# A change to a kernel

A Trainium2 kernel in Tile for eight cores. Each change is traced through the code before it is run; then its result is given, and at the end why.

## The inputs

From the reference program:

~~~python
kernel_name = 'mk_adaln_d1_jaxref_r4_a8c630'
_drawn_inputs = setup_float32
def setup_float32(seed: int=0):
    np.random.seed(seed)
    _w = jnp.asarray
    def _L0_attn_setup():
        import jax, jax.numpy as jnp
        import numpy as np
        B, S, DIM = (2, 512, 256)
        H, DH = (16, 64)
        WIN = 128
        key = jax.random.key(0)
        k1, k2, k3 = jax.random.split(key, 3)
        x = jax.random.normal(k1, (B, S, DIM), dtype=jnp.float32)
        Wqkv = jax.random.normal(k2, (DIM, 3 * H * DH), dtype=jnp.float32) * DIM ** (-0.5)
        Wout = jax.random.normal(k3, (H * DH, DIM), dtype=jnp.float32) * (H * DH) ** (-0.5)
        return {'x': x, 'Wqkv': Wqkv, 'Wout': Wout}
    _L0_attn_in = _L0_attn_setup()
    def _L0_ffn_setup():
        import math
        import jax, jax.numpy as jnp
        import numpy as np
        B, L, D, FF, E, K = (4, 512, 256, 1024, 8, 2)
        CAPACITY_FACTOR = 1.25
        T = B * L
        CAP = math.ceil(CAPACITY_FACTOR * T * K / E)
        key = jax.random.key(0)
        ks = jax.random.split(key, 7)
        return {'h': jax.random.normal(ks[0], (B, L, D), dtype=jnp.float32), 'gate_w': 0.02 * jax.random.normal(ks[1], (E, D), dtype=jnp.float32), 'gate_b': jnp.zeros((E,), dtype=jnp.float32), 'W1': 0.02 * jax.random.normal(ks[2], (E, D, FF), dtype=jnp.float32), 'b1': jnp.zeros((E, FF), dtype=jnp.float32), 'W2': 0.02 * jax.random.normal(ks[3], (E, FF, D), dtype=jnp.float32), 'b2': jnp.zeros((E, D), dtype=jnp.float32)}
    _L0_ffn_in = _L0_ffn_setup()
    _L0_c = _w((lambda *s: np.random.randn(*s).astype(np.float32) * 0.05)(2, 256))
    _L0_wmod = _w((lambda *s: np.random.randn(*s).astype(np.float32) * 0.05)(256, 6 * 256) * 256 ** (-0.5))
    _d = {'L0_attn_x': _L0_attn_in['x'], 'L0_attn_Wqkv': _L0_attn_in['Wqkv'], 'L0_attn_Wout': _L0_attn_in['Wout'], 'L0_ffn_gate_w': _L0_ffn_in['gate_w'], 'L0_ffn_gate_b': _L0_ffn_in['gate_b'], 'L0_ffn_W1': _L0_ffn_in['W1'], 'L0_ffn_b1': _L0_ffn_in['b1'], 'L0_ffn_W2': _L0_ffn_in['W2'], 'L0_ffn_b2': _L0_ffn_in['b2'], 'L0_c': _L0_c, 'L0_wmod': _L0_wmod}
    _x0 = _d['L0_attn_x']
    _d['L0_attn_x'] = jax.random.normal(jax.random.fold_in(jax.random.key(0), 1), (2, 2048, 256), dtype=_x0.dtype)
    del _x0
    return _d
def setup_float32(seed=0):
    import zlib
    import numpy as np
    out = dict(_drawn_inputs(seed))
    spreads = {'L0_ffn_gate_b': (0.0, 0.8), 'L0_ffn_b1': (0.0, 0.8), 'L0_ffn_b2': (0.0, 0.8)}
    factors = {'L0_ffn_gate_w': 5.811, 'L0_ffn_W1': 7.522, 'L0_ffn_W2': 6.024}
    for name, (base, spread) in spreads.items():
        noise = np.random.default_rng([zlib.crc32(name.encode()), seed]).standard_normal(out[name].shape)
        drawn = base * np.exp(spread * noise) if base else spread * noise
        out[name] = jnp.asarray(drawn.astype(out[name].dtype))
    for name, factor in factors.items():
        out[name] = (out[name] * factor).astype(out[name].dtype)
    return out
def setup_inputs():
    return {k: jnp.asarray(v).astype(jnp.bfloat16) for k, v in setup_float32(0).items()}
~~~

## The kernel

This version passes the check below. Parts that the changes do not touch are left out, as marked.

~~~python
import concourse.bass as bass
import concourse.tile as tile
from concourse import mybir
BF = mybir.dt.bfloat16
HF = mybir.dt.float16
F32 = mybir.dt.float32
U32 = mybir.dt.uint32
I32 = mybir.dt.int32
ACTF = mybir.ActivationFunctionType
ALU = mybir.AluOpType
AX = mybir.AxisListType
ENG = mybir.EngineType
# ... lines 13 to 19 left out
def kernel(tc, ins, outs):
# ... lines 21 to 24 left out
    W1, b1, W2, b2 = ins["L0_ffn_W1"], ins["L0_ffn_b1"], ins["L0_ffn_W2"], ins["L0_ffn_b2"]
# ... lines 26 to 29 left out
    with tc.sbuf_pool(name="const", bufs=1) as cp, tc.sbuf_pool(name="work", bufs=2) as wp, \
            tc.psum_pool(name="ps", bufs=1) as pp:
        bufs = {"s": 3, "a": 4, "acc": 1}
        def psum(tag, shape, dt, name):
            return pp.tile(shape, dt, name=name, tag=tag, bufs=bufs[tag])
        nc.scalar.preload_act_table_set("natural_log_exp_and_others")
        x_sb = cp.tile([128, 5, 256], BF, name="x_sb")
# ... lines 37 to 41 left out
        cT = cp.tile([128, 2], BF, name="cT")
        nc.scalar.dma_start(out=cT[:], in_=c[0, :].rearrange("(k p) -> p k", p=128))
        wmod_sb = cp.tile([128, 2, 1536], BF, name="wmod_sb")
        wmod_r = wmod[:, :].rearrange("(k p) e -> p k e", p=128)
        nc.scalar.dma_start(out=wmod_sb[:, :, 0:512], in_=wmod_r[:, :, 0:512])
        wqkv_sb = cp.tile([128, 2, 3072], BF, name="wqkv_sb")
# ... lines 48 to 51 left out
        wout_sb = cp.tile([128, 8, 256], BF, name="wout_sb")
        nc.sync.dma_start(out=wout_sb[:], in_=Wout[:, :].rearrange("(k p) e -> p k e", p=128))
        gw8 = cp.tile([8, 256], BF, name="gw8")
        nc.sync.dma_start(out=gw8[:], in_=gate_w[:, :])
        gbias = cp.tile([128, 8], BF, name="gbias")
# ... lines 57 to 65 stand in the diff
            nc.sync.dma_start(out=w1_sb[:, e], in_=W1[e].rearrange("(k p) f -> p k f", p=128))
            nc.sync.dma_start(out=w2_sb[:, e], in_=W2[e].rearrange("(k p) d -> p k d", p=128))
        order = tc.manual_schedule(engines={ENG.PE, ENG.DVE, ENG.Activation, ENG.Pool})
        order.__enter__()
        wz = cp.tile([128, 512], BF, name="wz")
# ... lines 71 to 80 left out
        nc.gpsimd.affine_select(out=ident[:], in_=ones_f[:], compare_op=ALU.is_equal, fill=0.0, base=0,
                                pattern=[[-1, 128]], channel_multiplier=1)
        ones_b = cp.tile([128, 128], BF, name="ones_b")
        nc.vector.memset(ones_b[:], 1.0)
        tri_b = cp.tile([128, 128], BF, name="tri_b")
        nc.gpsimd.affine_select(out=tri_b[:], in_=ones_b[:], compare_op=ALU.is_ge, fill=0.0, base=0,
# ... lines 87 to 107 left out
        nc.vector.tensor_scalar(out=fmask[:], in0=flag[:], scalar1=-1.0, scalar2=1e30, op0=ALU.add, op1=ALU.mult)
# ... lines 109 to 116 left out
        ident_b = cp.tile([128, 128], BF, name="ident_b")
        nc.vector.tensor_copy(ident_b[:], ident[:])
        ce = cp.tile([128, 2], F32, name="ce")
        nc.scalar.activation(out=ce[:], in_=cT[:], func=ACTF.Exp, scale=-1.0)
        nc.vector.tensor_scalar(out=ce[:], in0=ce[:], scalar1=1.0, scalar2=None, op0=ALU.add)
        nc.vector.reciprocal(out=ce[:], in_=ce[:])
        sc = cp.tile([128, 2], F32, name="sc")
        nc.vector.tensor_tensor(out=sc[:], in0=cT[:], in1=ce[:], op=ALU.mult)
# ... lines 125 to 139 left out
        side = ["a"]
# ... lines 141 to 144 left out
        def gate(g, m):
            shape = list(m.shape)
            sg = wp.tile(shape, F32, name="sg%d" % shape[1], bufs=1)
            nc.vector.tensor_scalar(out=sg[:], in0=m, scalar1=0.0, scalar2=2.0, op0=ALU.is_ge, op1=ALU.mult)
            yield
            mag = wp.tile(shape, F32, name="mag%d" % shape[1], bufs=1)
            nc.vector.scalar_tensor_tensor(out=mag[:], in0=sg[:], scalar=-1.0, in1=m, op0=ALU.add, op1=ALU.mult)
            yield
            nc.vector.tensor_scalar(out=mag[:], in0=mag[:], scalar1=0.25, scalar2=None, op0=ALU.max)
            yield
            nc.vector.scalar_tensor_tensor(out=g, in0=sg[:], scalar=-1.0, in1=mag[:], op0=ALU.add, op1=ALU.mult)
            yield
# ... lines 157 to 165 left out
        def ln1(blocks, between=lambda: None):
# ... lines 167 to 183 left out
            nc.scalar.activation(out=h_n[:, last, :], in_=x_sb[:, last, :], func=ACTF.Identity, scale=rs1[:, last - lo:last - lo + 1],
                                 bias=nmr[:, 0:1])
# ... lines 186 to 205 left out
        def emit(g, n=1000):
            for _ in range(n):
                if next(g, "end") == "end":
                    return
# ... lines 210 to 218 left out
        def v_half(j, hf):
            yield "psum"
            ps = psum(side[0], [128, 512], F32, "vps")
            for k in range(2):
                nc.tensor.matmul(ps[:], lhsT=hT[:, k, j * 128:(j + 1) * 128],
                                 rhs=wqkv_sb[:, k, 2048 + hf * 512:2048 + (hf + 1) * 512], start=(k == 0), stop=(k == 1))
            yield
            dst = v_sb[:, j, hf * 8:hf * 8 + 8, 0:64]
            src = ps[:].rearrange("p (h d) -> p h d", d=64)
            if j == 0 and hf == 0:
                nc.vector.tensor_scalar(out=dst, in0=src, scalar1=flag[:, 0:1], scalar2=None, op0=ALU.mult)
            elif j == 0:
                nc.scalar.activation(out=dst, in_=src, func=ACTF.Identity, scale=flag[:, 0:1])
            elif hf == 0:
                nc.vector.tensor_copy(dst, src)
            else:
                nc.scalar.copy(out=dst, in_=src)
            yield
        def qk_pair(hf, p):
            q0 = 256 * hf
            ps = psum("a", [128, 512], F32, "qps")
# ... lines 240 to 244 left out
            ps = psum("a", [128, 512], F32, "kps")
# ... lines 246 to 292 left out
        def sums_in_range(hf):
# ... lines 294 to 300 left out
            ps = psum("a", [1, 32], F32, "okp")
            nc.tensor.matmul(ps[:], lhsT=one_c[:], rhs=eq[:], start=True, stop=True)
            yield
            ok = wp.tile([1, 1], I32, name="ok")
            nc.vector.tensor_reduce(out=ok[:], in_=ps[:], op=ALU.min, axis=AX.X)
# ... lines 306 to 308 left out
        def attend_safe(hf, acc):
            bank, bank2 = [psum("s", [128, 512], F32, "bank%d" % i) for i in range(2)]
            ss = wp.tile([128, 512], F32, name="ss", tag="ohw", bufs=1)
            ptt = wp.tile([128, 512], HF, name="ptt", tag="ohw2", bufs=1)
            o = wp.tile([128, 2, 128], F32, name="so", tag="yb", bufs=1)
            col = wp.tile([128, 4], F32, name="col", bufs=1)
            mx, rc = col[:, 0:2], col[:, 2:4]
            nc.tensor.matmul(acc[:].rearrange("p a b -> p (a b)"), lhsT=wz[:, 0:128], rhs=wz[:], start=True, stop=True)
            qp = wp.tile([128, 256], HF, name="qp", bufs=1)
            kp = wp.tile([128, 384], HF, name="kp", bufs=1)
            vp = wp.tile([128, 3, 130], HF, name="vp", bufs=1)
            wo = wp.tile([128, 256], HF, name="wo", bufs=1)
            with tc.For_i(0, 8) as p:
# ... lines 322 to 325 left out
                for i in range(2):
# ... lines 327 to 334 left out
                    if kb == 0:
                        nc.vector.tensor_scalar(out=s3[:, :, 0:128], in0=s3[:, :, 0:128], scalar1=fmask[:, 0:1], scalar2=None, op0=ALU.add)
                    for base, sgn in ((-1, 1), (128, -1)):
                        nc.gpsimd.affine_select(out=s3, in_=s3, compare_op=ALU.is_ge, fill=-1e30, base=base,
                                                pattern=[[0, 2], [sgn, 256]], channel_multiplier=-sgn)
                    nc.vector.tensor_reduce(out=mx, in_=s3, op=ALU.max, axis=AX.X)
                    nc.vector.tensor_scalar(out=mx, in0=mx, scalar1=-0.125, scalar2=None, op0=ALU.mult)
                    for h in range(2):
                        nc.scalar.activation(out=s3[:, h, :], in_=s3[:, h, :], func=ACTF.Exp, scale=0.125, bias=mx[:, h:h + 1])
# ... lines 344 to 351 left out
                    nc.vector.reciprocal(out=rc.unsqueeze(2), in_=av[:, :, 64:65])
                    nc.vector.tensor_tensor(out=o[:, i, :].rearrange("p (h d) -> p h d", h=2), in0=av[:, :, 0:64],
                                            in1=rc.unsqueeze(2).to_broadcast([128, 2, 64]), op=ALU.mult)
# ... lines 355 to 358 left out
                    nc.tensor.matmul(acc[:, i, :], lhsT=ptt[:, i * 128:(i + 1) * 128], rhs=wo[:],
                                     start=False, stop=True, skip_group_check=True)
        gwm = cp.tile([128, 2, 8], F32, name="gwm")
        cstB = cp.tile([128, 8], F32, name="cstB")
# ... lines 363 to 368 stand in the diff
        ga_b = cp.tile([128, 256], F32, name="ga_b")
        def prep_ga():
            yield "psum"
            yield from mod_cols(4, 12)
            nc.vector.tensor_scalar(out=cb1[:], in0=modT[:, 4, :], scalar1=1.0, scalar2=None, op0=ALU.add)
            yield "psum"
            gp = psum(side[0], [128, 512], F32, "gp")
            mod_rows(gp, 0, 2)
            mod_rows(gp, 1, 4)
            yield
            nc.vector.tensor_scalar(out=cbR[:], in0=gp[:, 256:512], scalar1=1.0, scalar2=None, op0=ALU.add)
            yield
            yield from gate(ga_b[:], gp[:, 0:256])
        def prep_sb():
            yield "psum"
            gp = psum(side[0], [128, 512], F32, "gp")
            mod_rows(gp, 0, 3)
            yield
            nc.vector.tensor_copy(sbR[:], gp[:, 0:256])
# ... lines 388 to 397 stand in the diff
            nc.vector.tensor_copy(sbB[:], sb.unsqueeze(2).to_broadcast([128, 2, 128]))
            yield "psum"
            ps = psum(side[0], [128, 256], BF, "gwp")
            for k in range(2):
                nc.tensor.transpose(ps[:, k * 8:(k + 1) * 8], gw8[:, k * 128:(k + 1) * 128], ident_b[0:8, 0:8])
            nc.tensor.transpose(ps[:, 128:256], b1n[:], ident_b[:])
            yield
            nc.vector.tensor_copy(gwTf[:].rearrange("p a b -> p (a b)"), ps[:, 0:16])
            yield
            nc.vector.tensor_copy(b1f[:].rearrange("p a b -> p (a b)"), ps[:, 128:192])
            yield
            for k in range(2):
                nc.vector.tensor_scalar(out=gwm[:, k, :], in0=gwTf[:, k, :], scalar1=cb1[:, k:k + 1], scalar2=None, op0=ALU.mult)
            yield "psum"
            ps2 = psum(side[0], [128, 512], F32, "cstp")
            for k in range(2):
                nc.tensor.matmul(ps2[:, 0:8], lhsT=sbB[:, k, :], rhs=gwTf[:, k, :], start=(k == 0), stop=(k == 1))
            for k in range(2):
                nc.tensor.matmul(ps2[:, 8:16], lhsT=ones_f[:], rhs=gwm[:, k, :], start=(k == 0), stop=(k == 1))
            yield
            nc.vector.tensor_tensor(out=cstB[:], in0=ps2[:, 0:8], in1=gbias[:], op=ALU.add)
            nc.vector.tensor_copy(sumB[:], ps2[:, 8:16])
            yield
        x1 = cp.tile([128, 4, 256], F32, name="x1")
        mv2 = cp.tile([128, 4, 2], F32, name="mv2")
        rs2 = cp.tile([128, 4], F32, name="rs2")
        mb2 = cp.tile([128, 4], F32, name="mb2")
        h2b = cp.tile([128, 4, 256], BF, name="h2b")
        lg = cp.tile([128, 4, 8], F32, name="lg")
        def post(hf, acc):
            bl = slice(2 * hf, 2 * hf + 2)
            for i in range(2):
                nc.vector.tensor_tensor(out=x1[:, 2 * hf + i, :], in0=acc[:, i, :], in1=x_sb[:, 1 + 2 * hf + i, :], op=ALU.add)
                yield
            st = wp.tile([128, 2, 6], F32, name="st")
            for i in range(2):
                nc.vector.bn_stats(out=st[:, i, :], in_=x1[:, 2 * hf + i, :])
# ... lines 435 to 439 left out
            for i in range(2):
                for k in range(2):
                    nc.tensor.transpose(tq[:, (2 * i + k) * 128:(2 * i + k + 1) * 128], x1[:, 2 * hf + i, k * 128:(k + 1) * 128], ident[:])
            yield
            nc.scalar.activation(out=rs2[:, bl], in_=mv2[:, bl, 1], func=ACTF.Ln, bias=eps_t[:, 0:1])
            x1T = wp.tile([128, 512], F32, name="x1T", bufs=1)
            nc.scalar.copy(out=x1T[:], in_=tq[:])
            yield
            nc.scalar.activation(out=rs2[:, bl], in_=rs2[:, bl], func=ACTF.Exp, scale=-0.5)
# ... lines 449 to 455 left out
            nc.vector.scalar_tensor_tensor(out=mb2[:, bl], in0=mv2[:, bl, 0], scalar=-1.0, in1=rs2[:, bl], op0=ALU.mult, op1=ALU.mult)
            cs = wp.tile([128, 2, 8], F32, name="cs")
            for i in range(2):
                nc.vector.scalar_tensor_tensor(out=cs[:, i, :], in0=sumB[:], scalar=mb2[:, 2 * hf + i:2 * hf + i + 1], in1=cstB[:], op0=ALU.mult, op1=ALU.add)
            yield
            for i in range(2):
# ... lines 462 to 476 stand in the diff
            yield
        m8 = cp.tile([128, 4, 8], F32, name="m8")
        ix = cp.tile([128, 4, 8], U32, name="ix")
        oh = cp.tile([128, 4, 3, 8], BF, name="oh")
        slot = cp.tile([128, 4, 2], F32, name="slot")
        prb = cp.tile([128, 4, 2], F32, name="prb")
# ... lines 483 to 488 left out
        done = set()
        def routing(hf):
# ... lines 491 to 497 left out
            nc.vector.tensor_tensor(out=oh[:, bl, 0:2, :], in0=ix[:, bl, 0:2].unsqueeze(3).to_broadcast([128, 2, 2, 8]),
                                    in1=iota8[:].unsqueeze(1).unsqueeze(1).to_broadcast([128, 2, 2, 8]), op=ALU.is_equal)
            yield
            nc.vector.tensor_tensor(out=oh[:, bl, 2, :], in0=oh[:, bl, 0, :], in1=oh[:, bl, 1, :], op=ALU.add)
            yield "psum"
            ps = psum("a", [128, 512], F32, "cps")
            f = lambda i: oh[:, 2 * hf + i].rearrange("p c e -> p (c e)")
            nc.tensor.matmul(ps[:, 48:72], lhsT=ones_b[:], rhs=f(0), start=True, stop=False)
            nc.tensor.matmul(ps[:, 48:72], lhsT=ones_b[:], rhs=f(1), start=False, stop=True)
            nc.tensor.matmul(ps[:, 0:24], lhsT=tri_b[:], rhs=f(0), start=True, stop=True)
            nc.tensor.matmul(ps[:, 24:48], lhsT=ones_b[:], rhs=f(0), start=True, stop=False)
            nc.tensor.matmul(ps[:, 24:48], lhsT=tri_b[:], rhs=f(1), start=False, stop=True)
            yield
            cc = cc_[hf]
            nc.vector.tensor_copy(cc[:].rearrange("p i f -> p (i f)"), ps[:, 0:72])
            yield
            n_e = cc[:, 2, 16:24]
            inc = incs[hf] = wp.tile([128, 8], F32, name="inc")
            if hf == 0:
                nc.vector.tensor_scalar(out=nb[0][:, 0, :], in0=n_e, scalar1=1.0, scalar2=None, op0=ALU.max)
# ... lines 518 to 523 stand in the diff
            else:
                nr = wp.tile([128, 8], F32, name="nr", bufs=1)
                m = 8 - E0
                nc.vector.tensor_copy(nr[:, 0:m], n_e[:, E0:8])
                nc.vector.tensor_copy(nr[:, m:8], n_e[:, 0:E0])
                nc.vector.scalar_tensor_tensor(out=nb[1][:, 0, :], in0=n_e, scalar=1.0, in1=n0m[:], op0=ALU.max, op1=ALU.add)
                yield
                nc.vector.tensor_tensor_scan(out=inc[:], data0=nr[:], data1=zero8[:], initial=0.0, op0=ALU.add, op1=ALU.add)
                nc.vector.tensor_tensor(out=nb[1][:, 1, E0:8], in0=inc[:, 0:m], in1=nr[:, 0:m], op=ALU.subtract)
                nc.vector.tensor_tensor(out=nb[1][:, 1, 0:E0], in0=inc[:, m:8], in1=nr[:, m:8], op=ALU.subtract)
                done.add(1)
            yield
        def places(hf):
            bl = slice(2 * hf, 2 * hf + 2)
            cc, inc = cc_[hf], incs[hf]
            nc.vector.tensor_copy(inc[:], nb[hf][:, 1, :])
            yield
            sl = wp.tile([128, 2, 8], F32, name="sl")
            nc.vector.tensor_tensor(out=sl[:], in0=cc[:, 0:2, 16:24], in1=inc[:].unsqueeze(1).to_broadcast([128, 2, 8]), op=ALU.add)
            yield
            sl2 = wp.tile([128, 2, 2, 8], F32, name="sl2")
            nc.vector.tensor_tensor(out=sl2[:], in0=sl[:].unsqueeze(2).to_broadcast([128, 2, 2, 8]), in1=oh[:, bl, 0:2, :], op=ALU.mult)
            yield
            nc.vector.tensor_reduce(out=slot[:, bl, :], in_=sl2[:], op=ALU.add, axis=AX.X)
            yield
        def probs():
            ex = wp.tile([128, 4, 8], F32, name="ex", bufs=1)
            nc.vector.tensor_tensor(out=ex[:], in0=m8[:], in1=m8[:, :, 0:1].to_broadcast([128, 4, 8]), op=ALU.subtract)
            yield
            nc.scalar.activation(out=ex[:], in_=ex[:], func=ACTF.Exp)
            yield
            yield
            se = wp.tile([128, 4, 1], F32, name="se", bufs=1)
            nc.vector.tensor_reduce(out=se[:], in_=ex[:], op=ALU.add, axis=AX.X)
            yield
            nc.vector.reciprocal(out=se[:], in_=se[:])
            yield
            nc.vector.tensor_tensor(out=prb[:], in0=ex[:, :, 0:2], in1=se[:].to_broadcast([128, 4, 2]), op=ALU.mult)
            yield
        ybT = [cp.tile([128, 2, 768], BF, name="ybT%d" % h) for h in range(2)]
# ... lines 564 to 576 left out
        chain = []
        waiting = []
        def fill(psum_ok=True):
            if waiting and not psum_ok:
                return
            waiting.clear()
            while chain:
                try:
                    if next(chain[0]):
                        waiting.append(1)
                    return
                except StopIteration:
                    chain.pop(0)
        late = {}
        jobs = [(0, e) for e in range(E0)] + [(2, e) for e in range(E0, 8)] + [(1, e) for e in range(E0)]
        G = len(jobs)
        class Experts:
# ... lines 594 to 597 left out
            def load(self, hf):
                self.posr[hf] = wp.tile([128, 2, 8], F32, name="posr%d" % hf, bufs=1)
                oh2 = oh[:, 2 * hf:2 * hf + 2, 2, :]
                if hf == 0:
                    nc.vector.tensor_tensor(out=self.posr[0][:], in0=cc_[0][:, 0:2, 16:24], in1=oh2, op=ALU.mult)
                else:
                    p1 = wp.tile([128, 2, 8], F32, name="posq", bufs=1)
                    nc.vector.tensor_tensor(out=p1[:], in0=cc_[1][:, 0:2, 16:24], in1=n0m[:].unsqueeze(1).to_broadcast([128, 2, 8]), op=ALU.add)
                    nc.vector.tensor_tensor(out=self.posr[1][:], in0=p1[:], in1=oh2, op=ALU.mult)
                ld = lambda ap, et, lo, hi: nc.values_load_multi_w_load_instructions(
                    ap, engines=[et], min_val=lo, max_val=hi, skip_runtime_bounds_check_because=why)[1]
                es = slice(0, E0 if hf == 0 else 8)
                self.ns[hf] = {key: ld(nb[hf][0:1, 0, es], engs[key][1], 1, 512) for key in ("dve", "pe", "act")}
                self.base[hf] = ld(nb[hf][0:1, 1, :], ENG.Activation, 0, 512)
                if hf == 1:
                    self.n0 = ld(n0i[0:1, E0:8], ENG.Activation, 0, 256)
            def pick(self, g):
# ... lines 615 to 617 left out
                for key in ("dve", "pe", "act"):
                    eng = engs[key][0]
                    one, step = consts[key]
# ... lines 621 to 633 left out
                for b in ((0, 1), (2, 3), (0, 1, 2, 3))[hf]:
                    wide = 512 if both else 256
                    if both:
                        tag = "h_n" if b < 2 else "hT"
                        if tag not in late:
                            late[tag] = cp.tile([128, 2, 512], BF, name="ohm" + tag, tag=tag)
# ... lines 640 to 645 left out
            def gather(self, g):
                hf, e = jobs[g]
                spe = self.shp["pe", g]
                ohe = self.ohe.pop(g)
                both = hf == 2
                if both:
                    if "xgm" not in late:
                        late["xgm"] = cp.tile([128, 2, 2, 512], BF, name="xgm", tag="wout_sb")
                    xg = late["xgm"][:, g % 2]
                    pss = [psum(tag, [128, 512], F32, "xps")[:] for tag in ("a", "acc")]
                else:
                    xg = wp.tile([128, 2, 256], BF, name="xg", bufs=3)
                    ps = psum("a", [128, 2, 256], F32, "xps")
                    pss = [ps[:, 0, :], ps[:, 1, :]]
                for k in range(2):
                    for i, (b, o) in enumerate(ohe):
                        nc.tensor.matmul(pss[k].shape_from_register(spe), lhsT=h2b[:, b, k * 128:(k + 1) * 128],
                                         rhs=o.shape_from_register(spe), start=(i == 0), stop=(i == len(ohe) - 1))
                if both:
                    sd, sa_ = self.shp["dve", g], self.shp["act", g]
                    nc.vector.tensor_copy(xg[:, 0, :].shape_from_register(sd), pss[0].shape_from_register(sd))
                    nc.scalar.activation(out=xg[:, 1, :].shape_from_register(sa_), in_=pss[1].shape_from_register(sa_), func=ACTF.Identity)
                else:
                    s2 = self.shp["dve2", g]
                    nc.vector.tensor_copy(xg[:].shape_from_register(s2), ps[:].shape_from_register(s2))
                self.xg[g] = xg
            def rest(self, g, i):
                for _ in range(self.rates[jobs[g][0]][i]):
                    fill()
            def mm1(self, g, f0):
                hf, e = jobs[g]
                spe, sact = self.shp["pe", g], self.shp["act", g]
                xg = self.xg[g]
                hm = self.hm.setdefault(g, [])
                if hf == 2:
                    sd = self.shp["dve", g]
                    for f in range(f0, f0 + 4):
                        on_act = f % 2 == 0
                        o = psum("s" if on_act else "a", [128, 512], F32, "hps")
                        for k in range(2):
                            nc.tensor.matmul(o[:].shape_from_register(spe), lhsT=w1_sb[:, e, k, f * 128:(f + 1) * 128],
                                             rhs=xg[:, k, :].shape_from_register(spe), start=(k == 0), stop=(k == 1))
                        if on_act:
                            m = wp.tile([128, 512], BF, name="hw%d" % f, tag="hm%d" % f, bufs=2)
                        else:
                            if "hv" not in late:
                                late["hv"] = cp.tile([128, 2, 4, 512], BF, name="hv", tag="v_sb")
                            m = late["hv"][:, g % 2, f // 2, :]
                        if on_act:
                            nc.scalar.activation(out=m[:].shape_from_register(sact), in_=o[:].shape_from_register(sact),
                                                 func=ACTF.Relu, bias=b1f[:, e, f:f + 1])
                        else:
                            nc.vector.tensor_scalar(out=m.shape_from_register(sd), in0=o[:].shape_from_register(sd),
                                                    scalar1=b1f[:, e, f:f + 1], scalar2=0.0, op0=ALU.add, op1=ALU.max)
                            self.rest(g, f // 2 % 2)
                        hm.append(m[:] if on_act else m)
                    return
                sdve2 = self.shp["dve2", g]
                for f in (f0, f0 + 2):
                    on_act = f == f0
                    o = psum("s" if on_act else "a", [128, 2, 256], F32, "hps")
                    for j in range(2):
                        for k in range(2):
                            nc.tensor.matmul(o[:, j, :].shape_from_register(spe), lhsT=w1_sb[:, e, k, (f + j) * 128:(f + j + 1) * 128],
                                             rhs=xg[:, k, :].shape_from_register(spe), start=(k == 0), stop=(k == 1 and on_act))
                        if not on_act:
                            c0 = e * 8 + f + j
                            nc.tensor.matmul(o[:, j, :].shape_from_register(spe), lhsT=b1n[:],
                                             rhs=ident_b[:, c0:c0 + 1].to_broadcast([128, 256]).shape_from_register(self.shp["pe0", g]),
                                             start=False, stop=True)
                    m = wp.tile([128, 2, 256], BF, name="hm%d" % f, bufs=2)
                    if on_act:
                        for j in range(2):
                            nc.scalar.activation(out=m[:, j, :].shape_from_register(sact), in_=o[:, j, :].shape_from_register(sact),
                                                 func=ACTF.Relu, bias=b1f[:, e, f + j:f + j + 1])
                    else:
                        nc.vector.tensor_scalar(out=m[:].shape_from_register(sdve2), in0=o[:].shape_from_register(sdve2),
                                                scalar1=0.0, scalar2=None, op0=ALU.max)
                    self.rest(g, 0 if on_act else 1)
                    hm += [m[:, 0, :], m[:, 1, :]]
            def y(self, g, k):
                if jobs[g][0] == 2:
                    return ytiles[k][:].rearrange("p a b -> p (a b)")
                return ytiles[g % 2][:, k, :]
            def mm2(self, g, k):
                e = jobs[g][1]
# ... lines 732 to 741 stand in the diff
                    y = self.y(g, k)
                    nc.scalar.copy(out=ybT[0][:, k, bass.ds(self.base[0][e], 256)], in_=y[:, 0:256])
# ... lines 744 to 764 stand in the diff
        every = cp.tile([128, 8, 16], F32, name="every")
        cw = cp.tile([128, 4, 2], F32, name="cw")
        def exchange_counts():
            cnt2 = cp.tile([128, 16], F32, name="cnt2")
            nc.vector.tensor_tensor(out=cnt2[:], in0=cc_[0][:, 2, 0:16], in1=cc_[1][:, 2, 0:16], op=ALU.add)
            with tc.collective(replica_groups=[list(range(8))], shared_outs=[every[:]], sems=1) as cc:
                (recv,) = cc.sems
                inc = cc.remote_dma_broadcast_einops(every[:], cnt2[:], remote_sem=recv, repeat="R p f -> S p R f")
                cc.wait_inc(recv, inc, acquire=[every[:]])
            yield
        def keep_weights():
            base = cp.tile([128, 16], F32, name="base")
            ev2 = cp.tile([128, 16, 8], F32, name="ev2")
            nc.vector.tensor_tensor(out=ev2[:], in0=every[:].rearrange("p r f -> p f r"),
                                    in1=ltm[:].unsqueeze(1).to_broadcast([128, 16, 8]), op=ALU.mult)
            yield
            nc.vector.tensor_reduce(out=base[:], in_=ev2[:], op=ALU.add, axis=AX.X)
            yield
            base1 = cp.tile([128, 16], F32, name="base1")
            nc.vector.tensor_tensor(out=base1[:], in0=base[:], in1=cc_[0][:, 2, 0:16], op=ALU.add)
            pos = cp.tile([128, 4, 16], F32, name="pos")
            for hf, b in ((0, base), (1, base1)):
                nc.vector.tensor_tensor(out=pos[:, 2 * hf:2 * hf + 2, :], in0=cc_[hf][:, 0:2, 0:16],
                                        in1=b[:].unsqueeze(1).to_broadcast([128, 2, 16]), op=ALU.add)
                yield
# ... lines 790 to 798 stand in the diff
            if hf == 0:
                late["ohs"] = cp.tile([128, 2, 2, 2, 512], BF, name="ohs", tag="kT")
            ohs_ = late["ohs"]
            for i in range(2):
                for ch in range(2):
                    nc.gpsimd.tensor_scalar(out=ohs_[:, hf, i, ch, :], in0=iotaS[:], scalar1=slot[:, 2 * hf + i, ch:ch + 1], scalar2=None,
                                            op0=ALU.is_equal)
                    yield
        def diagonals(hf):
            if hf == 0:
                late["diag"] = wp.tile([128, 4, 2, 128], BF, name="diag", tag="ohw", bufs=1)
            diag = late["diag"]
            for i in range(2):
                for ch in range(2):
                    b = 2 * hf + i
                    nc.vector.tensor_scalar(out=diag[:, b, ch, :], in0=ident_b[:], scalar1=cw[:, b, ch:ch + 1], scalar2=None, op0=ALU.mult)
                yield
        def weights(hf):
            ohs_, diag = late["ohs"], late["diag"]
            for j in range(2):
# ... lines 819 to 826 left out
                nc.scalar.copy(out=ohT[hf][:, 2 * j:2 * j + 2, :], in_=wps[:])
                yield
        res = [cp.tile([128, 2, 256], BF, name="res%d" % h) for h in range(2)]
        combined = set()
        def combine(hf):
            yb = wp.tile([128, 4, 256], BF, name="yb", bufs=1)
            for j in range(2):
                yt = psum("a", [128, 2, 256], BF, "ytp")
                for s in range(2):
                    for k in range(2):
                        q = 2 * j + s
                        nc.tensor.transpose(yt[:, s, k * 128:(k + 1) * 128], ybT[hf][:, k, q * 128:(q + 1) * 128], ident_b[:])
                yield
                nc.vector.tensor_tensor(out=yb[:, 2 * j:2 * j + 2, :], in0=yt[:], in1=gb_b[:].unsqueeze(1).to_broadcast([128, 2, 256]), op=ALU.mult)
                yield
# ... lines 842 to 849 stand in the diff
                if i == 1:
                    combined.add(hf)
                yield
        of = out[:, :, :].rearrange("b s d -> (b s) d").rearrange("(r i p) d -> p r i d", r=8, p=128)
        def send(hf, work=()):
            fin = cp.tile([128, 2, 8, 256], BF, name="fin%d" % hf, tag="wqkv_sb" if hf == 0 else "kq")
            with tc.collective(replica_groups=[list(range(8))], shared_outs=[fin[:, 0], fin[:, 1]], sems=2) as cc:
                for w in work:
                    emit(w)
# ... lines 859 to 863 left out
                nc.sync.dma_start(out=of[:, :, 2 * hf + i, :], in_=fin[:, i])
        for j in (1, 2, 0):
            for h in range(2):
                emit(v_half(j, h))
# ... lines 868 to 874 stand in the diff
                    fill(psum_ok or t >= 9 or side[0] == "acc")
            def project(u):
                hf, p = seq[u]
                if p == 0:
                    accs[hf] = psum("acc", [128, 2, 256], F32, "acc")
                attn_proj(p, oTs.pop(u), accs[hf])
            if t + 1 < N:
                qk_pair(*seq[t + 1])
                if t == 11:
                    while chain:
                        fill()
                    project(7)
# ... lines 887 to 892 stand in the diff
                rest()
            if t < N:
                pts[t] = attn_scores(*seq[t])
                rest()
            mid()
            if t - 3 in os_:
                oTs[t - 3] = attn_tr(*seq[t - 3], os_.pop(t - 3))
            if t - 4 in oTs:
                project(t - 4)
            rest(True)
# ... lines 903 to 909 stand in the diff
            at(t, 1 if t < 6 else 2)
            if 2 <= t:
                nc.gpsimd.tensor_tensor(out=woutg[:, t - 2, :], in0=wout_sb[:, t - 2, :], in1=ga_b[:], op=ALU.mult)
        nc.gpsimd.tensor_tensor(out=woutg[:, 7, :], in0=wout_sb[:, 7, :], in1=ga_b[:], op=ALU.mult)
        while chain:
            fill()
        chain.append(sums_in_range(0))
# ... lines 917 to 928 stand in the diff
        y_psum("a")
        at(16, 0)
        ex.pick(2)
        ex.gather(1)
        ex.mm1(0, 0)
        at(17, 0)
# ... lines 935 to 964 stand in the diff
        ex.step(7)
        ex.step(8)
        while chain:
            fill()
        ex.step(9)
        chain.extend([combine(0), diagonals(1), weights(1)])
        for g in range(10, G + 1):
            ex.step(g)
            if g == 11:
                while 0 not in combined:
                    fill()
                send(0)
        while chain:
            fill()
        ex.store(G - 1, 1)
        send(1, [combine(1)])
        order.__exit__(None, None, None)
~~~

## The check

Each version is built for the chip and then run in the instruction-level simulator with its race detector on. The run must end, and the outputs must be finite and agree with the reference within bounds. A version can fail by a data race, a semaphore race, a deadlock, NaN or inf, wrong values, a read of memory that it has not written, or a refusal by the build. The simulator fills memory that was never written with NaN and refuses most reads of bytes that still belong to an earlier tile. Tile gives a tile its slot at its first write; tiles of one tag take their slots in the order in which the code first writes them, while other ready work may be reordered; a deadlock over slots is found when the kernel is built.

## Change 1, to the kernel above

~~~diff
--- before.py
+++ after.py
@@ -57,9 +57,8 @@
         nc.sync.dma_start(out=gbias[:], in_=gate_b[:].rearrange("(o e) -> o e", o=1).to_broadcast([128, 8]))
         b1n = cp.tile([128, 128], BF, name="b1n")
         nc.sync.dma_start(out=b1n[0:64, :], in_=b1[:, :].rearrange("e (f p) -> (e f) p", p=128))
-        b2n = cp.tile([128, 256], BF, name="b2n")
-        nc.gpsimd.memset(b2n[:], 0.0)
-        nc.sync.dma_start(out=b2n[0:8, :], in_=b2[:, :])
+        b2n = cp.tile([8, 256], BF, name="b2n")
+        nc.sync.dma_start(out=b2n[:], in_=b2[:, :])
         w1_sb = cp.tile([128, 8, 2, 1024], BF, name="w1_sb")
         w2_sb = cp.tile([128, 8, 8, 256], BF, name="w2_sb")
         for e in range(8):
@@ -363,6 +362,8 @@
         sumB = cp.tile([128, 8], F32, name="sumB")
         b1f = cp.tile([128, 8, 8], F32, name="b1f")
         gb_b = cp.tile([128, 256], F32, name="gb_b")
+        b2g = cp.tile([8, 256], BF, name="b2g")
+        w8T = cp.tile([8, 4, 128], BF, name="w8T")
         cbR = cp.tile([128, 256], F32, name="cbR")
         sbR = cp.tile([128, 256], F32, name="sbR")
         woutg = cp.tile([128, 8, 256], HF, name="woutg")
@@ -388,10 +389,18 @@
             yield
         def prep_gb():
             yield "psum"
-            gp = psum(side[0], [128, 512], F32, "gp")
+            gp = psum("a", [128, 512], F32, "gp")
             mod_rows(gp, 0, 5)
-            yield
-            yield from gate(gb_b[:], gp[:, 0:256])
+            m = wp.tile([128, 256], F32, name="gbm", tag="mag256", bufs=1)
+            nc.vector.tensor_copy(m[:], gp[:, 0:256])
+            sg = wp.tile([128, 256], F32, name="gbs", tag="sg256", bufs=1)
+            nc.gpsimd.tensor_scalar(out=sg[:], in0=m[:], scalar1=0.0, scalar2=2.0, op0=ALU.is_ge, op1=ALU.mult)
+            nc.gpsimd.tensor_scalar(out=sg[:], in0=sg[:], scalar1=-1.0, scalar2=None, op0=ALU.add)
+            nc.gpsimd.tensor_tensor(out=m[:], in0=m[:], in1=sg[:], op=ALU.mult)
+            nc.gpsimd.tensor_scalar(out=m[:], in0=m[:], scalar1=0.25, scalar2=None, op0=ALU.max)
+            nc.gpsimd.tensor_tensor(out=gb_b[:], in0=m[:], in1=sg[:], op=ALU.mult)
+            nc.gpsimd.tensor_tensor(out=b2g[:], in0=b2n[:], in1=gb_b[0:8, :], op=ALU.mult)
+            yield
         def prep_gate():
             gwTf = wp.tile([128, 2, 8], F32, name="gwTf", bufs=1)
             sbB = wp.tile([128, 2, 128], F32, name="sbB", bufs=1)
@@ -462,15 +471,19 @@
                 nc.vector.scalar_tensor_tensor(out=lg[:, 2 * hf + i, :], in0=lp[:, i * 8:i * 8 + 8], scalar=rs2[:, 2 * hf + i:2 * hf + i + 1],
                                                in1=cs[:, i, :], op0=ALU.mult, op1=ALU.add)
             yield
-        def modulate(i, on_dve):
+        def modulate(i, how):
             hm_ = wp.tile([128, 256], F32, name="hmod", bufs=2)
-            if on_dve:
+            if how == "dve":
                 nc.vector.scalar_tensor_tensor(out=hm_[:], in0=x1[:, i, :], scalar=mv2[:, i, 0:1], in1=cbR[:], op0=ALU.subtract, op1=ALU.mult)
                 yield
                 nc.vector.scalar_tensor_tensor(out=h2b[:, i, :], in0=hm_[:], scalar=rs2[:, i:i + 1], in1=sbR[:], op0=ALU.mult, op1=ALU.add)
             else:
-                nc.scalar.activation(out=hm_[:], in_=x1[:, i, :], func=ACTF.Identity, scale=rs2[:, i:i + 1], bias=mb2[:, i:i + 1])
-                yield
+                if how == "act":
+                    nc.scalar.activation(out=hm_[:], in_=x1[:, i, :], func=ACTF.Identity, scale=rs2[:, i:i + 1], bias=mb2[:, i:i + 1])
+                    yield
+                else:
+                    nc.gpsimd.tensor_scalar(out=hm_[:], in0=x1[:, i, :], scalar1=rs2[:, i:i + 1], scalar2=mb2[:, i:i + 1],
+                                            op0=ALU.mult, op1=ALU.add)
                 nc.gpsimd.tensor_tensor(out=hm_[:], in0=hm_[:], in1=cbR[:], op=ALU.mult)
                 yield
                 nc.gpsimd.tensor_tensor(out=h2b[:, i, :], in0=hm_[:], in1=sbR[:], op=ALU.add)
@@ -518,6 +531,7 @@
                 nc.vector.tensor_tensor_scan(out=inc[:], data0=n_e, data1=zero8[:], initial=0.0, op0=ALU.add, op1=ALU.add)
                 yield
                 nc.vector.tensor_tensor(out=nb[0][:, 1, :], in0=inc[:], in1=n_e, op=ALU.subtract)
+                done.add(0)
                 yield
                 nc.vector.tensor_copy(n0m[:, E0:8], n_e[:, E0:8])
                 nc.vector.tensor_copy(n0i[:], n_e)
@@ -732,10 +746,7 @@
                 spe, hm, y = self.shp["pe", g], self.hm[g], self.y(g, k)
                 for f in range(8):
                     nc.tensor.matmul(y.shape_from_register(spe), lhsT=w2_sb[:, e, f, k * 128:(k + 1) * 128],
-                                     rhs=hm[f].shape_from_register(spe), start=(f == 0), stop=False)
-                nc.tensor.matmul(y.shape_from_register(spe), lhsT=b2n[:, k * 128:(k + 1) * 128],
-                                 rhs=ident_b[:, e:e + 1].to_broadcast([128, y.shape[1]]).shape_from_register(self.shp["pe0", g]),
-                                 start=False, stop=True)
+                                     rhs=hm[f].shape_from_register(spe), start=(f == 0), stop=(f == 7))
             def store(self, g, k):
                 hf, e = jobs[g]
                 if hf == 2:
@@ -744,21 +755,21 @@
                     nc.scalar.copy(out=ybT[1][:, k, bass.ds(self.base[1][e], 256)], in_=y[:, bass.ds(self.n0[e - E0], 256)])
                 elif k == 1:
                     nc.scalar.copy(out=ybT[hf][:, :, bass.ds(self.base[hf][e], 256)], in_=ytiles[g % 2][:])
-            def step(self, g, mid=(), pick=True):
-                if g + 2 < G and pick:
+            def step(self, g, mid=lambda: None, late=lambda: None, ahead=True):
+                if g + 2 < G and ahead:
                     self.pick(g + 2)
-                if g + 1 < G:
+                if g + 1 < G and ahead:
                     self.gather(g + 1)
                 if g < G:
                     self.mm1(g, 0)
-                for m in mid:
-                    m()
+                mid()
                 if 0 <= g - 2:
                     self.store(g - 2, 1)
                 if 0 <= g - 1:
                     self.mm2(g - 1, 0)
                 if g < G:
                     self.mm1(g, 4)
+                late()
                 if 0 <= g - 1:
                     self.store(g - 1, 0)
                     self.mm2(g - 1, 1)
@@ -790,9 +801,19 @@
             nc.vector.scalar_tensor_tensor(out=pos[:], in0=pos[:], scalar=CAP, in1=oh[:, :, 0:2, :].rearrange("p i c e -> p i (c e)"),
                                            op0=ALU.is_le, op1=ALU.mult)
             yield
+            nc.vector.tensor_tensor(out=pos[:].rearrange("p i (c e) -> p (i c) e", c=2), in0=pos[:].rearrange("p i (c e) -> p (i c) e", c=2),
+                                    in1=prb[:].rearrange("p i c -> p (i c)").unsqueeze(2).to_broadcast([128, 8, 8]), op=ALU.mult)
+            yield
             nc.vector.tensor_reduce(out=cw[:], in_=pos[:].rearrange("p i (c e) -> p i c e", c=2), op=ALU.add, axis=AX.X)
             yield
-            nc.vector.tensor_tensor(out=cw[:], in0=cw[:], in1=prb[:], op=ALU.mult)
+            w8 = cp.tile([128, 4, 8], BF, name="w8")
+            nc.vector.tensor_tensor(out=w8[:], in0=pos[:, :, 0:8], in1=pos[:, :, 8:16], op=ALU.add)
+            yield "psum"
+            ps = psum("a", [8, 4, 128], BF, "w8p")
+            for b in range(4):
+                nc.tensor.transpose(ps[:, b, :], w8[:, b, :], ident_b[:])
+            yield
+            nc.vector.tensor_copy(w8T[:], ps[:])
             yield
         ohT = [cp.tile([128, 4, 256], BF, name="ohT%d" % h) for h in range(2)]
         def slots(hf):
@@ -842,8 +863,9 @@
             yield
             for i in range(2):
                 ps = psum("a", [128, 256], F32, "fps")
+                nc.tensor.matmul(ps[:], lhsT=w8T[:, 2 * hf + i, :], rhs=b2g[:], start=True, stop=False)
                 for s in range(4):
-                    nc.tensor.matmul(ps[:], lhsT=ohT[hf][:, s, i * 128:(i + 1) * 128], rhs=yb[:, s, :], start=(s == 0), stop=(s == 3))
+                    nc.tensor.matmul(ps[:], lhsT=ohT[hf][:, s, i * 128:(i + 1) * 128], rhs=yb[:, s, :], start=False, stop=(s == 3))
                 yield
                 yield
                 nc.vector.tensor_tensor(out=res[hf][:, i, :], in0=ps[:], in1=x1[:, 2 * hf + i, :], op=ALU.add)
@@ -868,7 +890,7 @@
         seq = [(hf, p) for hf in range(2) for p in range(8)]
         pts, os_, oTs, accs = {}, {}, {}, {}
         N = len(seq)
-        def at(t, n, mid=lambda: None):
+        def at(t, n, mid=lambda: None, first=lambda: None):
             ns = [n] * 4 if isinstance(n, int) else list(n)
             def rest(psum_ok=False):
                 for _ in range(ns.pop(0)):
@@ -887,6 +909,7 @@
                     with tc.If(oks[0] < 128, preferred_fallthrough_block=True):
                         attend_safe(0, accs[0])
                     chain.extend([post(0, accs[0]), routing(0)])
+                first()
                 rest(True)
             if t - 2 in pts:
                 os_[t - 2] = attn_av(*seq[t - 2], pts.pop(t - 2))
@@ -903,7 +926,7 @@
         ex = Experts(((2, 2), (2, 2), (1, 1)))
         qk_pair(0, 0)
         side[0] = "acc"
-        chain.extend([prep_ga(), ln1((3, 4)), v_half(3, 0), v_half(3, 1), v_half(4, 0), v_half(4, 1), prep_gate(), prep_sb()])
+        chain.extend([prep_ga(), ln1((3, 4)), v_half(3, 0), v_half(3, 1), v_half(4, 0), v_half(4, 1), prep_gate(), prep_sb(), prep_gb()])
         for t in range(9):
             if t == 4:
                 side[0] = "a"
@@ -917,12 +940,19 @@
         at(9, (0, 0, 0, 1))
         at(10, (1, 1, 1, 0))
         at(11, (2, 0, 1, 3))
-        m0, m1 = modulate(0, False), modulate(1, True)
+        m0, m1 = modulate(0, "act"), modulate(1, "dve")
         at(12, (1, 1, 0, 2))
         emit(m1, 1)
-        at(13, (2, 1, 1, 1), lambda: emit(m0, 2))
-        at(14, (1, 1, 1, 1), lambda: emit(m0))
-        at(15, (0, 0, 0), lambda: (emit(m1), ex.load(0), ex.pick(0), ex.pick(1)))
+        at(13, (2, 1, 1, 1), first=lambda: emit(m0, 2))
+        emit(m0)
+        at(14, (0, 0, 1, 3))
+        def start():
+            emit(m1)
+            ex.load(0)
+            ex.pick(0)
+            ex.pick(1)
+        at(15, (0, 0, 0), start)
+        assert 0 in done
         while chain:
             fill()
         ex.gather(0)
@@ -935,30 +965,41 @@
         g1 = sums_in_range(1)
         emit(g1, 2)
         ex.mm1(0, 4)
-        emit(g1, 1)
         at(18, 0)
-        emit(g1, 1)
+        emit(g1, 2)
         def guard():
             at(19, 0)
             emit(g1)
             with tc.If(oks[1] < 128, preferred_fallthrough_block=True):
                 attend_safe(1, accs[1])
-            chain.extend([post(1, accs[1]), routing(1), modulate(2, True), modulate(3, True)])
+            chain.extend([post(1, accs[1]), routing(1)])
             fill()
             fill()
-        ex.step(1, [guard])
+        ex.step(1, guard)
+        fill()
         y_psum("a")
-        ex.step(2, pick=False)
-        while 1 not in done:
-            fill()
-        ex.load(1)
-        while chain:
-            fill()
-        ex.pick(4)
-        chain.extend([places(0), places(1), probs(), exchange_counts(), slots(0), slots(1), prep_gb()])
-        ex.step(3)
-        for g in range(4, 7):
-            ex.step(g)
+        ms = []
+        def all_slots():
+            emit(slots(0))
+            emit(slots(1))
+            yield
+        def norm():
+            ms.extend([modulate(2, "pool"), modulate(3, "act")])
+            emit(ms[0])
+            emit(ms[1])
+        ex.gather(3)
+        ex.step(2, norm, ahead=False)
+        def merge():
+            while 1 not in done:
+                fill()
+            ex.load(1)
+            ex.pick(4)
+            ex.pick(5)
+        ex.step(3, merge, lambda: ex.gather(4), ahead=False)
+        chain.extend([exchange_counts(), places(0), places(1), all_slots(), probs()])
+        ex.step(4)
+        ex.step(5)
+        ex.step(6)
         while chain:
             fill()
         chain.extend([keep_weights(), diagonals(0), weights(0)])
~~~

### Trace

1. Hunks in order.
- `b2n` becomes `[8, 256]`; its Pool memset goes.
- New `b2g [8,256]` and `w8T [8,4,128]`, bf16.
- `prep_gb`: PSUM tag "a", tags `mag256`/`sg256`, sign gate moved to Pool, writes `gb_b` and `b2g`.
- `modulate` gets "dve", "act" and "pool".
- `done.add(0)` in `routing`.
- `mm2` drops its bias matmul, so `stop=(f == 7)`.
- `step` gets `mid`, `late`, `ahead`.
- `keep_weights` scales `pos` by `prb`, builds `w8`, transposes it through PSUM "a".
- `combine` opens its group with `w8T`/`b2g`.
- `at` gets `first`; the driver moves `modulate`, `gather`, `pick`, `load`, `slots`, `probs`, `prep_gb`.

2. Bias algebra. Before, each expert column held y + b2, scaled by `gb_b` and weighted by `cw`. Now `b2g = b2n * gb_b[0:8, :]`. `gb_b` must be the same on every partition, as its use on token rows in `combine` shows, so rows 0 to 7 suffice. The added product is sum over e of w8[t,e]·b2[e,d]·gb[d]. `pos` has layout (c e); `pos[:, :, 0:8] + pos[:, :, 8:16]` gives kept weight per expert. A dropped choice has 0 there, as in `cw`. The values agree, apart from bf16 rounding.

3. Views. `p i (c e) -> p (i c) e` has strides 16 and 8, which merge into 8 rows of 8. `prb` as `p (i c)` is 8 values, broadcast over e. The reduce to `cw` then gives keep·prb, so removing the later multiply is exact.

4. Matmul legality. `w8[:, b, :]` is [128,8]; its transpose fills `ps[:, b, :]`, [8,128] bf16, even runs, 1,024 bytes in one bank. The Trainium skill's PSUM page says such a transpose overwrites and clears bits; four into one bank lose nothing because none accumulates. In `combine`, K=8, both operands start at partition 0, output [128,256] F32. The new matmul has `start=True` and the four others `start=False`, last with stop. One group, one bank.

5. `mm2`. Does removing the last matmul leave columns unwritten? It covered the same `y.shape_from_register(spe)` as the eight kept, so coverage is unchanged, and the group closes at f=7.

6. `prep_gb` on Pool. Pool may not touch PSUM: `nc.vector.tensor_copy(m[:], gp[:, 0:256])` evacuates first, and every Pool operand after it is SBUF. sg=2·[m>=0]-1, m·sg=|m|, max 0.25, times sg: the same as `gate`. Tags `mag256` and `sg256` were used by `gate(ga_b...)`, earlier in the same chain, and its last reader is issued before. Partitions match across Pool operations, so no Q7 core reads another's output.

7. Could the fixed tag "a" in `prep_gb` strike while `side[0]` is "acc"? Four fills per `at` for t=0..3 give 16; `prep_gb` stands behind `prep_ga`, `ln1`, four `v_half` (three yields each), `prep_gate` and `prep_sb`. It starts after t=4, at a fill where PSUM is allowed, and `gp` is read in the same chunk.

8. Is `mb2` for block 0 written before m0 now? m0 moved from `mid` to `first` of `at(13)`. Fills on post(0): `at(11)` gives 2+0+1+3=6, `at(12)` gives 1+1+0+2=4; so 10, against 14 before. Parts of `post` and `routing` are left out, so a bound is needed. The earlier `ex.load(0)` came after 6+4+5+4=19 fills and read `nb[0][:, 1]`. Let P be the yields of `post` and r those in the hidden head of `routing`. That write happens in fill P+r+6, so P+r <= 13. `mb2` is written two yields before the end of `post`, in fill P-1. It needs P <= 11, which holds for r >= 2.

9. For blocks 2 and 3, `norm` comes after two fills in `guard`, four in `mm1(1, 4)`, one `fill()`, four in `mm1(2, 0)`: 11. That needs P <= 12, so r >= 1. The hidden head must write `m8` and `ix`; its yields are not printed. This is a residual doubt, not a finding.

10. `assert 0 in done`: new fills are 6+4+(2+1+1+1)+(0+0+1+3)=19, the same as before at the load. `done.add(0)` directly follows the `nb[0][:, 1]` write, so the assertion holds.

11. Expert pipeline. Step 1 picks 3 and gathers 2. `ex.gather(3)` precedes step 2. In step 3 `merge` drains to `done` 1, runs `load(1)`, picks 4 and 5; `late` gathers 4. Step 4 picks 6 and gathers 5. No job is skipped or repeated. Does pick(5) before gather(4) spoil one-hots? The earlier order was pick(4), then in step 3 pick(5), gather(4): the same writes and reads in the same sequence. The parameter `late` shadows the dictionary only within `step`, whose body uses it only as a call; `pick`, `gather` and `mm1` keep the outer one.

12. gather(4) reads `h2b` of blocks 2 and 3: `norm` emits both generators fully in step 2. It takes "acc", whose previous tile is read by post(1)'s first two chunks, already issued. "hmod" has two slots; its users for blocks 0 and 1 are issued in full before `norm` starts those for blocks 2 and 3.

13. `places`, `all_slots` and `probs` run in steps 4 to 6 and are drained before `keep_weights`; `slot` precedes `slots`, `prb` precedes its new read. `w8T` is drained before `combine(0)`.

14. `w8p` holds an "a" slot over one yield. With `mm1` of joint jobs, each "a" tile is read by DVE before the next `rest`, whose fill issues the `w8T` copy. No cyclic wait appears.

15. Weighing: nothing is found that fails for certain. The riskiest access is the early read of `mb2`; `ex.load(0)` after 19 fills bounds it, short of the hidden yields. The forecast is that the version passes.

Verdict before the run: it passes the check (chance of passing: 82 in 100).

### Result

The version passed the check.

## Why change 1 passed

A near version read memory that it had not written, or went out of bounds:

~~~text
concourse.bass_interp.WorkerFailure: Worker process crashed during simulation: 6 (exit code 1)
Worker 6 raised RuntimeError: Attempt to read data for sbuf tensor slot_293 (id: 71) accessed memory that's uninitialized
~~~

From that version to this one:

~~~diff
--- before.py
+++ after.py
@@ -980,4 +980,8 @@
         y_psum("a")
         ms = []
+        def all_slots():
+            emit(slots(0))
+            emit(slots(1))
+            yield
         def norm():
             ms.extend([modulate(2, "pool"), modulate(3, "act")])
@@ -993,8 +997,6 @@
             ex.pick(5)
         ex.step(3, merge, lambda: ex.gather(4), ahead=False)
-        chain.extend([exchange_counts(), places(0), places(1), probs()])
+        chain.extend([exchange_counts(), places(0), places(1), all_slots(), probs()])
         ex.step(4)
-        emit(slots(0))
-        emit(slots(1))
         ex.step(5)
         ex.step(6)
~~~

The easiest break is the new place of the one-hots. `slots` reads `scalar1=slot[:, 2 * hf + i, ch:ch + 1]`, and only the last operation of `places`, `nc.vector.tensor_reduce(out=slot[:, bl, :], ...)`, writes it. The rule comes from the code: `emit` runs a generator at once, while a generator in `chain` advances only with `fill()`.

The near version called `emit(slots(0))` directly after `ex.step(4)`. If job 4 is joint, as the code around `ex.load(1)` suggests (the line setting `E0` is left out), `rest` makes 4 fills there: one for `exchange_counts`, then three yields of `places(0)`. The reduce belongs to the fourth, so `slot` was unwritten. With a single-half job, 8 fills would stop at the third yield of `places(1)`, leaving the second half of `slot` unwritten. Either count fits the message: `slot_293` carries the name of the tile `slot`, which worker 6 read uninitialised.

Here `chain.extend([exchange_counts(), places(0), places(1), all_slots(), probs()])` lets `all_slots` start only once both `places` are exhausted, however many fills a step makes. The following `while chain:` finishes the rest before `keep_weights`, `diagonals` and `weights` are queued.

On a chip. No chip run of this version is shown, and a pass in the simulator leaves that open.

The trace in hindsight. The forecast was right. Step 13 covers the deciding order with "`slot` precedes `slots`", but without quoting the chain list or counting fills; the trace named `mb2` as the riskiest access instead. Step 7 is false in "Four fills per `at` for t=0..3 give 16": one `rest()` stands under `if t - 2 in pts`, so t=0 and t=1 make three each, 14 in all. Its conclusion stands, since the printed yields of `prep_ga` and the four `v_half` already number at least 20. Steps 8 and 9 rest on left-out parts of `post` and `routing`; the pass settles in simulation that `mb2` is written in time. Steps 9 and 12 also take the value of `E0` from context. Step 14 looks at the wrong jobs: `w8p` is written in the ninth fill of `keep_weights`, and step 7 makes only four, so it falls in step 8, whose job `(1, 0)` is single-half. There the transposes and the `w8T` copy come in the two fills of one `rest`, with no other "a" tile between them, so its conclusion stands. Step 2 calls the rows that `gb_b` scales in `combine` token rows; they are slots of `ybT`, which leaves its argument intact.

To carry over. When a generator's work is moved between a direct `emit` and a queue advanced by `fill()`, count the fills up to the direct call and check that the producer's last yield, the one that writes the tile, has been passed.
